# Vector-engine layer-norm helpers of the first stage: narrower `norm` signature and uniform waits in `prepare_apply`

A Trainium2 kernel in raw Bass, reviewed for correctness before it was run.

## The reference

~~~python
import numpy as np
import jax
import jax.numpy as jnp
def _softmax(x, axis=-1):
    return jax.nn.softmax(x, axis=axis)
def _gelu(x):
    return jax.nn.gelu(x, approximate=True)
def _silu(x):
    return jax.nn.silu(x)
def _sigmoid(x):
    return jax.nn.sigmoid(x)
def _layernorm(x, axis=-1, eps=1e-05):
    m = jnp.mean(x, axis=axis, keepdims=True)
    v = jnp.var(x, axis=axis, keepdims=True)
    return (x - m) / jnp.sqrt(v + eps)
def _scatter_add(tgt, idx, src, axis=0):
    return tgt.at[idx].add(src)
def _segment_sum(src, seg, n):
    return jax.ops.segment_sum(src, seg, n)
kernel_name = 'mk_flamingo_gated_d2_seqx_r4_66d0e7'
def setup_inputs(seed: int=0):
    np.random.seed(seed)
    _w = jnp.asarray
    def _rec_inputs():
        import jax
        import jax.numpy as jnp
        _rk = jax.random.key(seed)
        x = -0.0003929 + 0.9999 * jax.random.normal(jax.random.fold_in(_rk, 1), (16, 128, 1024), jnp.float32)
        _lenS = 128 - jax.random.randint(jax.random.fold_in(_rk, 7), (16,), 0, max(1, 128 // 4) + 1, jnp.int32)
        _lenS2 = 128 - jax.random.randint(jax.random.fold_in(_rk, 8), (16,), 0, max(1, 128 // 4) + 1, jnp.int32)
        _ctx_4096P = jax.random.normal(jax.random.fold_in(_rk, 11), (16, 16, 1024), jnp.float32)
        _ctx_4096c = jax.random.dirichlet(jax.random.fold_in(_rk, 511), 0.3 * jnp.ones((16,), jnp.float32), (16, 128))
        _ctx_4096t = jnp.einsum('bsk,bkd->bsd', _ctx_4096c, _ctx_4096P)
        _ctx_4096t = _ctx_4096t * jax.lax.rsqrt(jnp.mean(jnp.square(_ctx_4096t)) + 1e-12) * 0.953939
        ctx_4096 = 2.81802e-05 + 1.00001 * (_ctx_4096t + 0.3 * jax.random.normal(jax.random.fold_in(_rk, 611), (16, 128, 1024), jnp.float32))
        _validS = jnp.arange(128)[None, :] < _lenS[:, None]
        _validS2 = jnp.arange(128)[None, :] < _lenS2[:, None]
        _causal = jnp.tril(jnp.ones((128, 128), dtype=bool))
        mask_1x1xSxS2_bk0 = jnp.logical_not(jnp.broadcast_to(_validS2[0:1, None, None, :], (1, 1, 128, 128)))
        _g = jax.random.normal(jax.random.fold_in(_rk, 9001), (2, 2), jnp.float32)
        _g = jnp.sign(_g) * jnp.maximum(jnp.abs(_g), 1.0) + (_g == 0) * 1.0
        g_xattn = _g[0]
        g_ffn = _g[1]
        return (x, ctx_4096, mask_1x1xSxS2_bk0, g_xattn, g_ffn)
    x, ctx_4096, mask_1x1xSxS2_bk0, g_xattn, g_ffn = _rec_inputs()
    def _L0_xattn_setup():
        import jax, jax.numpy as jnp
        import numpy as np
        DIM = 128
        HEADS = 8
        DIM_HEAD = 64
        HIDDEN = HEADS * DIM_HEAD
        SCALE = DIM_HEAD ** (-0.5)
        key = jax.random.key(seed)
        ks = jax.random.split(key, 9)
        b, n = (8, 1024)
        std = 1.0 / np.sqrt(DIM)
        return {'q': jax.random.normal(ks[0], (b, DIM, n), jnp.float32), 'k': jax.random.normal(ks[1], (b, DIM, n), jnp.float32), 'v': jax.random.normal(ks[2], (b, DIM, n), jnp.float32), 'Wq': jax.random.normal(ks[3], (HIDDEN, DIM), jnp.float32) * std, 'Wk': jax.random.normal(ks[4], (HIDDEN, DIM), jnp.float32) * std, 'Wv': jax.random.normal(ks[5], (HIDDEN, DIM), jnp.float32) * std, 'Wo': jax.random.normal(ks[6], (DIM, HIDDEN), jnp.float32) * (1.0 / np.sqrt(HIDDEN)), 'bo': jax.random.normal(ks[7], (DIM,), jnp.float32) * 0.01, 'g': jnp.ones((1, DIM, 1), jnp.float32)}
    _L0_xattn_all = _L0_xattn_setup()
    _L0_xattn_in = {k: v for k, v in _L0_xattn_all.items() if k in ('Wq', 'Wk', 'Wv', 'Wo', 'bo', 'g')}
    del _L0_xattn_all
    def _L0_ffn_setup():
        import jax, jax.numpy as jnp
        import numpy as np
        E = 8
        R = 16
        TOP_K = 2
        SCALING = 32.0 / 16.0
        D_IN = 1024
        D_OUT = 1024
        key = jax.random.key(seed)
        ks = jax.random.split(key, 6)
        x = jax.random.normal(ks[0], (4, 512, D_IN), jnp.float32)
        Wb = jax.random.normal(ks[1], (D_OUT, D_IN), jnp.float32) * 0.02
        bias = jax.random.normal(ks[2], (D_OUT,), jnp.float32) * 0.02
        Wr = jax.random.normal(ks[3], (E, D_IN), jnp.float32) * 0.01
        A = jax.random.normal(ks[4], (E, R, D_IN), jnp.float32) * (1.0 / np.sqrt(D_IN))
        Bm = jax.random.normal(ks[5], (E, D_OUT, R), jnp.float32) * 0.01
        return {'x': x, 'Wb': Wb, 'bias': bias, 'Wr': Wr, 'A': A, 'Bm': Bm}
    _L0_ffn_all = _L0_ffn_setup()
    _L0_ffn_in = {k: v for k, v in _L0_ffn_all.items() if k in ('Wb', 'bias', 'Wr', 'A', 'Bm')}
    del _L0_ffn_all
    def _L1_xattn_setup():
        import jax, jax.numpy as jnp
        import numpy as np
        B, T, D_MODEL = (1, 512, 1024)
        NUM_Q_HEADS, NUM_KV_HEADS, KEY_SIZE = (32, 8, 128)
        ATTN_MULT = 0.08838834764831845
        MAX_ATTN_VAL = 30.0
        def rotate_half(x):
            x1, x2 = jnp.split(x, 2, axis=-1)
            return jnp.concatenate((-x2, x1), axis=-1)
        def apply_rope(x):
            b, t, h, d = x.shape
            exponents = jnp.arange(0, d, 2, dtype=jnp.float32)
            inv_freq = 1.0 / 10000.0 ** (exponents / d)
            pos = jnp.arange(t, dtype=jnp.float32)
            phase = pos[:, None] * inv_freq[None, :]
            phase = jnp.tile(phase, (1, 2))[None, :, None, :]
            return (x * jnp.cos(phase) + rotate_half(x) * jnp.sin(phase)).astype(x.dtype)
        key = jax.random.key(seed)
        ks = jax.random.split(key, 8)
        query = jax.random.normal(ks[0], (B, T, D_MODEL), dtype=jnp.float32)
        kk = jax.random.normal(ks[1], (B, T, D_MODEL), dtype=jnp.float32)
        vv = jax.random.normal(ks[2], (B, T, D_MODEL), dtype=jnp.float32)
        mask = jnp.tril(jnp.ones((T, T), dtype=bool))[None, None, :, :]
        s = 0.02
        Wq = jax.random.normal(ks[3], (D_MODEL, NUM_Q_HEADS * KEY_SIZE), dtype=jnp.float32) * s
        Wk = jax.random.normal(ks[4], (D_MODEL, NUM_KV_HEADS * KEY_SIZE), dtype=jnp.float32) * s
        Wv = jax.random.normal(ks[5], (D_MODEL, NUM_KV_HEADS * KEY_SIZE), dtype=jnp.float32) * s
        Wo = jax.random.normal(ks[6], (NUM_Q_HEADS * KEY_SIZE, D_MODEL), dtype=jnp.float32) * s
        return {'query': query, 'key': kk, 'value': vv, 'mask': mask, 'Wq': Wq, 'Wk': Wk, 'Wv': Wv, 'Wo': Wo}
    _L1_xattn_all = _L1_xattn_setup()
    _L1_xattn_in = {k: v for k, v in _L1_xattn_all.items() if k in ('Wq', 'Wk', 'Wv', 'Wo')}
    del _L1_xattn_all
    def _L1_ffn_setup():
        import jax, jax.numpy as jnp
        import numpy as np
        @jax.custom_vjp
        def ste_sign(w):
            return jnp.sign(w)
        def _ste_fwd(w):
            return (jnp.sign(w), w)
        def _ste_bwd(w, g):
            mask = ((w > -1) & (w < 1)).astype(g.dtype)
            return (g * mask,)
        ste_sign.defvjp(_ste_fwd, _ste_bwd)
        key = jax.random.key(seed)
        k = jax.random.split(key, 6)
        B, S, H, O, E = (4, 512, 1024, 1024, 8)
        return {'x': jax.random.normal(k[0], (B, S, H), dtype=jnp.float32), 'weight': jax.random.normal(k[1], (O, H), dtype=jnp.float32) * 0.02, 'bias': jax.random.normal(k[2], (O,), dtype=jnp.float32) * 0.02, 'gate_w': jax.random.normal(k[3], (E, H), dtype=jnp.float32) * 0.02, 'in_channel_scale': jax.random.normal(k[4], (E, H), dtype=jnp.float32), 'out_channel_scale': jax.random.normal(k[5], (E, O), dtype=jnp.float32)}
    _L1_ffn_all = _L1_ffn_setup()
    _L1_ffn_in = {k: v for k, v in _L1_ffn_all.items() if k in ('weight', 'bias', 'gate_w', 'in_channel_scale', 'out_channel_scale')}
    del _L1_ffn_all
    return {'x': x, 'ctx_4096': ctx_4096, 'mask_1x1xSxS2_bk0': mask_1x1xSxS2_bk0, 'g_xattn': g_xattn, 'g_ffn': g_ffn, 'L0_xattn_Wq': _L0_xattn_in['Wq'], 'L0_xattn_Wk': _L0_xattn_in['Wk'], 'L0_xattn_Wv': _L0_xattn_in['Wv'], 'L0_xattn_Wo': _L0_xattn_in['Wo'], 'L0_xattn_bo': _L0_xattn_in['bo'], 'L0_xattn_g': _L0_xattn_in['g'], 'L0_ffn_Wb': _L0_ffn_in['Wb'], 'L0_ffn_bias': _L0_ffn_in['bias'], 'L0_ffn_Wr': _L0_ffn_in['Wr'], 'L0_ffn_A': _L0_ffn_in['A'], 'L0_ffn_Bm': _L0_ffn_in['Bm'], 'L1_xattn_Wq': _L1_xattn_in['Wq'], 'L1_xattn_Wk': _L1_xattn_in['Wk'], 'L1_xattn_Wv': _L1_xattn_in['Wv'], 'L1_xattn_Wo': _L1_xattn_in['Wo'], 'L1_ffn_weight': _L1_ffn_in['weight'], 'L1_ffn_bias': _L1_ffn_in['bias'], 'L1_ffn_gate_w': _L1_ffn_in['gate_w'], 'L1_ffn_in_channel_scale': _L1_ffn_in['in_channel_scale'], 'L1_ffn_out_channel_scale': _L1_ffn_in['out_channel_scale']}
def reference(x, ctx_4096, mask_1x1xSxS2_bk0, g_xattn, g_ffn, L0_xattn_Wq, L0_xattn_Wk, L0_xattn_Wv, L0_xattn_Wo, L0_xattn_bo, L0_xattn_g, L0_ffn_Wb, L0_ffn_bias, L0_ffn_Wr, L0_ffn_A, L0_ffn_Bm, L1_xattn_Wq, L1_xattn_Wk, L1_xattn_Wv, L1_xattn_Wo, L1_ffn_weight, L1_ffn_bias, L1_ffn_gate_w, L1_ffn_in_channel_scale, L1_ffn_out_channel_scale):
    import jax
    import jax.numpy as jnp
    def _L0_xattn_ref(q, k, v, Wq, Wk, Wv, Wo, bo, g):
        import jax, jax.numpy as jnp
        import numpy as np
        DIM = 128
        HEADS = 8
        DIM_HEAD = 64
        HIDDEN = HEADS * DIM_HEAD
        SCALE = DIM_HEAD ** (-0.5)
        b = q.shape[0]
        qh = jnp.einsum('bcn,oc->bon', q, Wq).reshape(b, HEADS, DIM_HEAD, -1)
        kh = jnp.einsum('bcn,oc->bon', k, Wk).reshape(b, HEADS, DIM_HEAD, -1)
        vh = jnp.einsum('bcn,oc->bon', v, Wv).reshape(b, HEADS, DIM_HEAD, -1)
        qh = jax.nn.softmax(qh, axis=-2) * SCALE
        kh = jax.nn.softmax(kh, axis=-1)
        context = jnp.einsum('bhdn,bhen->bhde', kh, vh)
        out = jnp.einsum('bhde,bhdn->bhen', context, qh)
        out = out.reshape(b, HIDDEN, -1)
        out = jnp.einsum('bcn,oc->bon', out, Wo) + bo[None, :, None]
        norm = jnp.maximum(jnp.sqrt(jnp.sum(out * out, axis=1, keepdims=True)), 1e-12)
        return out / norm * g * np.sqrt(DIM)
    def _L0_ffn_ref(x, Wb, bias, Wr, A, Bm):
        import jax, jax.numpy as jnp
        import numpy as np
        E = 8
        R = 16
        TOP_K = 2
        SCALING = 32.0 / 16.0
        D_IN = 1024
        D_OUT = 1024
        xf = x.reshape(-1, x.shape[-1])
        T = xf.shape[0]
        logits = xf @ Wr.T
        probs = jax.nn.softmax(logits, axis=-1)
        topk_p, topk_i = jax.lax.top_k(probs, TOP_K)
        topk_p = topk_p / jnp.sum(topk_p, axis=-1, keepdims=True)
        w = jnp.zeros((T, E), xf.dtype).at[jnp.arange(T)[:, None], topk_i].add(topk_p)
        h = jnp.einsum('ti,eri->ter', xf, A)
        lora = jnp.einsum('ter,te,eor->to', h, w, Bm) * SCALING
        base = xf @ Wb.T + bias
        out = (base + lora).reshape(*x.shape[:-1], D_OUT)
        return out
    def _L1_xattn_ref(query, key, value, mask, Wq, Wk, Wv, Wo):
        import jax, jax.numpy as jnp
        import numpy as np
        B, T, D_MODEL = (1, 512, 1024)
        NUM_Q_HEADS, NUM_KV_HEADS, KEY_SIZE = (32, 8, 128)
        ATTN_MULT = 0.08838834764831845
        MAX_ATTN_VAL = 30.0
        def rotate_half(x):
            x1, x2 = jnp.split(x, 2, axis=-1)
            return jnp.concatenate((-x2, x1), axis=-1)
        def apply_rope(x):
            b, t, h, d = x.shape
            exponents = jnp.arange(0, d, 2, dtype=jnp.float32)
            inv_freq = 1.0 / 10000.0 ** (exponents / d)
            pos = jnp.arange(t, dtype=jnp.float32)
            phase = pos[:, None] * inv_freq[None, :]
            phase = jnp.tile(phase, (1, 2))[None, :, None, :]
            return (x * jnp.cos(phase) + rotate_half(x) * jnp.sin(phase)).astype(x.dtype)
        b, t, _ = query.shape
        d = KEY_SIZE
        h, kv_h = (NUM_Q_HEADS, NUM_KV_HEADS)
        g = h // kv_h
        q = (query @ Wq).reshape(b, t, h, d)
        k = (key @ Wk).reshape(b, t, kv_h, d)
        v = (value @ Wv).reshape(b, t, kv_h, d)
        q = apply_rope(q)
        k = apply_rope(k)
        q = q.reshape(b, t, kv_h, g, d)
        logits = jnp.einsum('btkgd,bTkd->bkgtT', q, k).astype(jnp.float32)
        logits = logits * ATTN_MULT
        logits = MAX_ATTN_VAL * jnp.tanh(logits / MAX_ATTN_VAL)
        m = mask[:, :, None, :, :]
        logits = jnp.where(m, logits, -1e+30)
        weights = jax.nn.softmax(logits, axis=-1).astype(query.dtype)
        attn = jnp.einsum('bkgtT,bTkd->btkgd', weights, v)
        attn = attn.reshape(b, t, h * d)
        return attn @ Wo
    def _L1_ffn_ref(x, weight, bias, gate_w, in_channel_scale, out_channel_scale):
        import jax, jax.numpy as jnp
        import numpy as np
        @jax.custom_vjp
        def ste_sign(w):
            return jnp.sign(w)
        def _ste_fwd(w):
            return (jnp.sign(w), w)
        def _ste_bwd(w, g):
            mask = ((w > -1) & (w < 1)).astype(g.dtype)
            return (g * mask,)
        ste_sign.defvjp(_ste_fwd, _ste_bwd)
        B, S, H = x.shape
        xf = x.reshape(-1, H)
        router_logits = xf @ gate_w.T
        routing = jax.nn.softmax(router_logits.astype(jnp.float32), axis=1).astype(x.dtype)
        in_scale = routing @ in_channel_scale
        out_scale = routing @ out_channel_scale
        wb = ste_sign(weight)
        out = xf * in_scale @ wb.T * out_scale + bias
        return out.reshape(B, S, -1)
    x = x + jnp.tanh(g_xattn[0]) * _L0_xattn_ref(_layernorm(x, axis=-1), ctx_4096, ctx_4096, L0_xattn_Wq, L0_xattn_Wk, L0_xattn_Wv, L0_xattn_Wo, L0_xattn_bo, L0_xattn_g)
    x = x + jnp.tanh(g_ffn[0]) * _L0_ffn_ref(_layernorm(x, axis=-1), L0_ffn_Wb, L0_ffn_bias, L0_ffn_Wr, L0_ffn_A, L0_ffn_Bm)
    x = x + jnp.tanh(g_xattn[1]) * _L1_xattn_ref(_layernorm(x, axis=-1), ctx_4096, ctx_4096, mask_1x1xSxS2_bk0, L1_xattn_Wq, L1_xattn_Wk, L1_xattn_Wv, L1_xattn_Wo)
    x = x + jnp.tanh(g_ffn[1]) * _L1_ffn_ref(_layernorm(x, axis=-1), L1_ffn_weight, L1_ffn_bias, L1_ffn_gate_w, L1_ffn_in_channel_scale, L1_ffn_out_channel_scale)
    return x
_drawn_inputs = setup_inputs
def setup_inputs(seed=0):
    import zlib
    import numpy as np
    out = dict(_drawn_inputs(seed))
    spreads = {'g_ffn': (-1.0, 0.2), 'L0_xattn_g': (1.0, 0.2)}
    factors = {'L0_ffn_bias': 3.999, 'L1_ffn_bias': 8.0}
    for name, (base, spread) in spreads.items():
        noise = np.random.default_rng([zlib.crc32(name.encode()), seed]).standard_normal(out[name].shape)
        drawn = base * np.exp(spread * noise) if base else spread * noise
        out[name] = jnp.asarray(drawn.astype(out[name].dtype))
    for name, factor in factors.items():
        out[name] = (out[name] * factor).astype(out[name].dtype)
    return out
~~~

## The kernel before

This version passed the check below.

Parts that the change does not touch are left out, as marked.

~~~python
from contextlib import ExitStack
import math
import numpy as np
import concourse.bass as bass
from concourse import mybir
F32 = mybir.dt.float32
F32R = mybir.dt.float32r
U8 = mybir.dt.uint8
U32 = mybir.dt.uint32
ALU = mybir.AluOpType
ACT = mybir.ActivationFunctionType
AX = mybir.AxisListType
P = 128
BANK = 512
FIRST = 1
BATCH, SEQ, DM = 16, 128, 1024
KT = DM // P
EPS = 1e-5
SPLIT = (("hi", "hi"), ("hi", "lo"), ("lo", "hi"))
def linear_attention_moe_stage(nc, x_in, c_in, WqT, WkT, Wv, WoT, bo, g_norm, gate_x, gate_f, WbT, bias, AT, WrT,
                               BmT, prio, x_out, xnT_out, ctxT_out):
    H, DH = 8, 64
    HID = H * DH
    MT = HID // P
    NE, R = 8, 16
    ER = NE * R
    with ExitStack() as ctx:
        def sb(name, shape, dt=F32):
            return ctx.enter_context(nc.sbuf_tensor("a_" + name, shape, dt))
        def ps(name, cols):
            return ctx.enter_context(nc.psum_tensor("ap_" + name, [P, cols], F32))
        def sem(name):
            return ctx.enter_context(nc.semaphore("a_" + name))
# ... lines 34 to 46 left out
        tgb = sb("tgb", [P, DM])
        x_sb = [sb(f"xin{i}", [P, DM]) for i in range(2)]
        c_sb = [sb(f"c{i}", [P, DM]) for i in range(2)]
        xn_f = sb("xn_f", [P, DM])
        xn, cc = pair("xn", [P, DM]), pair("cc", [P, DM])
        cT = sb("cT", [P, KT, P])
# ... lines 53 to 61 left out
        ss, rn = sb("ss", [P, KT]), sb("rn", [P, KT])
        t_sb = sb("t_sb", [P, DM])
        x1, x1b = sb("x1", [P, DM]), sb("x1b", [P, DM])
        sq = x1
        hT = sb("hT", [ER, P])
        xT_f = xn_f[:, :].rearrange("p (k t) -> p k t", k=KT)
        xT = pair("xT", [P, KT, P])
        h_sb = sb("h_sb", [P, ER])
        ex, rt, sel, tmp = (sb(n, [P, NE]) for n in ("ex", "rt", "sel", "tmp"))
        sm = sb("sm", [P, 8])
        x2 = sb("x2", [P, DM])
        x2T = sb("x2T", [P, KT, P])
        diag = x2T
        ln = {n: (sb(f"st_{n}", [P, 2, 6]), sb(f"mv_{n}", [P, 2]), sb(f"rs_{n}", [P, 1])) for n in ("x", "1", "2")}
        raw = [t_sb, x1, x1b, x2]
        p_k = ps("k", DM)
        p_tr = [ps("t0", BANK), ps("t1", BANK)]
# ... lines 79 to 81 left out
        names = """k_used const_in const_pool const_act w_hi w_lo avo_done in_hi in_lo tr_done tr_out k_proj kmax_done kexp krec_done q_proj qmax_done qsub qexp
            qsum_done qrec_done qnorm g_out w2_done w2_out out_done o_out sq_done
            ss_done ss_out ss_pow diag_done spread_done t_done x1_done x1b_done xT_hi xT_lo lora_done
            route_max route_exp route_step h_done h_turned hT_out y_done x2_done ctxT_st xnT_st x2_st
            ctxT_free xnT_free x2_free"""
        S = {n: sem(n) for n in names.split()}
# ... lines 88 to 90 left out
        LN = {n: {k: sem(f"ln_{n}_{k}") for k in ("moments", "rstd", "done")} for n in ("x", "1", "2")}
        ATT_UNITS = [("ctx", 0), ("ctx", 1)] + [("q", r) for r in range(KT)] + [("k", r) for r in range(KT)]
        FULL_UNITS = ([("ctx", 0), ("ctx", 1), ("q", 0), ("q", 1), ("q", 2), ("x", 0), ("x", 1)]
                      + [("q", r) for r in range(3, KT)] + [("k", r) for r in range(6)]
                      + [("n", 0), ("n", 1), ("k", 6), ("k", 7)])
        FFN_UNITS = [("x", 0), ("x", 1), ("n", 0), ("n", 1)]
        W_CHUNKS = KT + 2
        class Step:
            def __init__(self, s0, c, att, ffn, half):
                self.s, self.c, self.att, self.ffn = s0 + c, c, att, ffn
                self.par, self.half = c % 2, half
                self.units = FULL_UNITS if att and ffn else ATT_UNITS if att else FFN_UNITS
                self.tr0 = (s0 + (c - 1)) * len(FULL_UNITS) + len(ATT_UNITS) if ffn else 0
                self.fresh = not ffn
            def at(self, n, k):
                return self.s * n + k
# ... lines 107 to 119 left out
        def batch(view, i):
            return view[bass.ds(i, 1)].rearrange("o p n -> (o p) n") if not isinstance(i, int) else view[i]
        def tview(view, s):
            return view[bass.ds(s, 1)].rearrange("o p k t -> (o p) k t") if not isinstance(s, int) else view[s]
        def heads(t):
            return t.rearrange("p (h d) -> p h d", h=H)
# ... lines 126 to 128 left out
        def _(sp):
            for name in ("ctxT_free", "xnT_free", "x2_free"):
                sp.sem_inc(S[name], 1)
            small = ((bo_sb, bo), (gn, g_norm), (tgx, gate_x), (tgf, gate_f), (tgb, bias), (prio_sb, prio),
# ... lines 133 to 135 left out
                     (ke[0:DH, 1, :].rearrange("e (h c) -> e h c", h=H), WoT.rearrange("(h e) c -> e h c", e=DH)))
            for dst, src in small:
                sp.dma_start(dst if isinstance(dst, bass.AP) else dst[:, :], src).then_inc(S["const_in"], 16)
            for i in range(W_CHUNKS):
                if i >= 4:
                    sp.wait_ge(S["w_lo"], FIRST + i - 3)
                src = (WqT, WkT)[i] if i < 2 else WbT[(i - 2) * P:(i - 1) * P, :]
                sp.dma_start(raw[i % 4][:, 0:src.shape[1]], src).then_inc(w_land[i % 4], 16)
                if i < 2:
                    sp.dma_start(c_sb[i][:, :], c_in[i]).then_inc(c_land[i], 16)
                    sp.dma_start(x_sb[i][:, :], x_in[i]).then_inc(x_land[i], 16)
            def body(z):
                if z.att:
                    sp.wait_ge(S["tr_out"], FIRST + z.unit(("ctx", 1)) + 1)
                    sp.dma_start(tview(ctxT_out, z.s), cT[:, :, :]).then_inc(S["ctxT_st"], 16)
                if z.ffn and z.c != BATCH - 1 and z.c != BATCH:
                    sp.wait_ge(S["x1_done"], FIRST + z.s)
                    sp.dma_start(x_sb[1 - z.par][:, :], batch(x_in, z.s + 1)).then_inc(x_land[1 - z.par], 16)
                    sp.dma_start(c_sb[1 - z.par][:, :], batch(c_in, z.s + 1)).then_inc(c_land[1 - z.par], 16)
                if z.ffn:
                    sp.wait_ge(S["x2_done"], FIRST + z.s)
                    sp.dma_start(batch(x_out, z.s - 1), x2[:, :]).then_inc(S["x2_st"], 16)
                if z.att:
                    sp.wait_ge(S["ctxT_st"], z.s * 16 + 16)
# ... lines 160 to 171 left out
        def _(pool):
            for name in ("const_pool", "w_lo", "in_lo", "qnorm", "ss_pow",
                         "diag_done", "x1b_done", "xT_lo"):
                pool.sem_inc(S[name], 1)
            for n in LN:
                pool.sem_inc(LN[n]["rstd"], 1)
            def lo(part, src, view=lambda t: t):
                return nc.gpsimd.tensor_tensor(view(part["lo"][:, :]), src, view(part["hi"][:, :]).bitcast(F32),
                                               ALU.subtract)
            nc.gpsimd.memset(eps[:, :], EPS).then_inc(S["const_pool"], 1)
# ... lines 182 to 188 left out
            pool.wait_ge(S["const_act"], FIRST + 2)
            nc.gpsimd.tensor_scalar(tgb[:, :], tgb[:, :], tgf[:, 0:1], None, ALU.mult).then_inc(S["const_pool"], 1)
            nc.gpsimd.tensor_scalar(sc[:, :], tgx[:, :], gn[:, 0:1], math.sqrt(SEQ), ALU.mult, ALU.mult)\
                .then_inc(S["const_pool"], 1)
# ... lines 193 to 200 left out
            def rstd(n, b):
# ... lines 202 to 207 left out
                nc.gpsimd.tensor_tensor(rs[:, :], rs[:, :], half_neg[:, 0:1], ALU.pow).then_inc(sems["rstd"], 1)
            def prepare(b, par):
                rstd("x", b)
                pool.wait_ge(S["in_hi"], FIRST + 2 * b + 1)
                lo(cc, c_sb[par][:, :]).then_inc(S["in_lo"], 1)
                pool.wait_ge(S["in_hi"], FIRST + 2 * b + 2)
                lo(xn, xn_f[:, :]).then_inc(S["in_lo"], 1)
            prepare(0, 0)
            def body(z):
# ... lines 217 to 237 left out
                if z.ffn:
                    pool.wait_ge(S["x1_done"], FIRST + s)
                    nc.gpsimd.tensor_tensor(x1b[:, :], x1[:, :], tgb[:, :], ALU.add).then_inc(S["x1b_done"], 1)
                if z.att:
                    q_norm(3)
                    q_norm(4)
                if z.ffn:
                    pool.wait_ge(S["xT_hi"], FIRST + s)
                    nc.gpsimd.tensor_tensor(xT["lo"][:, :, :], xT_f[:, :, :], xT["hi"][:, :, :].bitcast(F32),
                                            ALU.subtract).then_inc(S["xT_lo"], 1)
                if z.att:
                    for r in range(5, KT):
# ... lines 250 to 252 left out
                if z.att and z.c != BATCH - 1:
                    prepare(s + 1, 1 - z.par)
            steps(pool, body)
        @block.scalar
        def _(act):
# ... lines 258 to 260 left out
            A = nc.scalar.activation
# ... lines 262 to 272 left out
            act.wait_ge(S["const_pool"], FIRST + 7)
            def prepare(b, par, half):
                act.wait_ge(c_land[par], 16 * half + 16)
                act.wait_ge(S["k_proj"], FIRST + b * MT)
                A(cc["hi"][:, :], c_sb[par][:, :], ACT.Copy).then_inc(S["in_hi"], 1)
                act.wait_ge(LN["x"]["done"], FIRST + b + 1)
                act.wait_ge(S["q_proj"], FIRST + b * KT)
                A(xn["hi"][:, :], xn_f[:, :], ACT.Copy).then_inc(S["in_hi"], 1)
            prepare(0, 0, 0)
            def body(z):
                s = z.s
                def copy_out(name):
                    kind, r = name
                    u = z.unit(name)
                    src = p_tr[u % 2 if isinstance(u, int) else z.units.index(name) % 2]
                    t3 = src[:, :].rearrange("p (k n) -> p k n", k=4)
                    dst = {"ctx": lambda: cT[:, 4 * r:4 * r + 4, :],
                           "q": lambda: qT[:, :, r * P:(r + 1) * P],
                           "k": lambda: keT[r % 2][:, :].rearrange("p (k n) -> p k n", k=4),
                           "x": lambda: xT_f[:, 4 * r:4 * r + 4, :],
                           "n": lambda: x2T[:, 4 * r:4 * r + 4, :]}[kind]()
                    act.wait_ge(S["tr_done"], FIRST + u + 1)
                    A(dst, t3, ACT.Copy).then_inc(S["tr_out"], 1)
                def k_exp(m):
                    act.wait_ge(S["kmax_done"], FIRST + z.at(MT, m + 1))
# ... lines 298 to 308 left out
                for r in range(KT):
# ... lines 310 to 317 left out
                    if z.ffn and r == 4:
                        act.wait_ge(S["lora_done"], FIRST + s - 1)
                        act.wait_ge(S["xT_lo"], FIRST + s - 1)
                        act.wait_ge(S["in_lo"], FIRST + (z.at(2, 2) if z.att else 2 * s))
                        copy_out(("x", 0))
                        copy_out(("x", 1))
                        act.wait_ge(S["tr_out"], FIRST + z.unit(("x", 1)) + 1)
                        act.wait_ge(S["y_done"], FIRST + s - 1)
                        A(xT["hi"][:, :, :], xT_f[:, :, :], ACT.Copy).then_inc(S["xT_hi"], 1)
                    if z.ffn and r == 5:
                        act.wait_ge(S["route_max"], FIRST + s)
                        A(ex[:, :], p_g[:, ER:ER + NE], ACT.Exp, bias=sm[:, 0:1]).then_inc(S["route_exp"], 1)
                if z.att:
                    copy_out(("q", KT - 2))
                    copy_out(("q", KT - 1))
                    for r in range(6):
                        act.wait_ge(S["k_used"], FIRST + z.at(KT, max(r - 1, 0)))
                        copy_out(("k", r))
                if z.ffn:
                    act.wait_ge(S["xnT_free"], FIRST + s - 1)
                    copy_out(("n", 0))
                    copy_out(("n", 1))
                if z.att:
                    for r in range(6, KT):
                        act.wait_ge(S["k_used"], FIRST + z.at(KT, r - 1))
                        copy_out(("k", r))
                    if z.c != BATCH - 1:
                        prepare(s + 1, 1 - z.par, z.half + (1 if z.par else 0))
                    act.wait_ge(S["k_used"], FIRST + z.at(KT, KT))
                    A(g_sb[:, :], p_g[:, :], ACT.Copy).then_inc(S["g_out"], 1)
                    act.wait_ge(S["out_done"], FIRST + s + 1)
                    act.wait_ge(LN["1"]["done"], FIRST + s)
                    act.wait_ge(S["x1b_done"], FIRST + s)
                    A(sq[:, :], p_k[:, :], ACT.Square, bias=bo_sb[:, 0:1]).then_inc(S["sq_done"], 1)
                    act.wait_ge(S["t_done"], FIRST + s)
                    A(o_sb[:, :], p_k[:, :], ACT.Identity, bias=bo_sb[:, 0:1]).then_inc(S["o_out"], 1)
            steps(act, body)
        @block.vector
        def _(dve):
            for name in ("kmax_done", "qmax_done", "qsub", "qsum_done", "qrec_done", "ss_out", "t_done", "x1_done",
                         "route_max", "route_step", "h_done", "hT_out", "krec_done", "x2_done", "w2_out"):
                dve.sem_inc(S[name], 1)
            for n in LN:
                for k in ("moments", "done"):
                    dve.sem_inc(LN[n][k], 1)
            V = nc.vector
            def norm(n, src, dst, b, free):
                st, mv, rs = ln[n]
                sems = LN[n]
                dve.wait_ge(sems["moments"], FIRST + 4 * b)
                for h in range(2):
                    V.bn_stats(st[:, h, :], src[:, h * BANK:(h + 1) * BANK]).then_inc(sems["moments"], 1)
                dve.wait_ge(sems["moments"], FIRST + 4 * b + 2)
                dve.wait_ge(sems["done"], FIRST + b)
                dve.sem_inc(sems["moments"], 1)
                V.bn_aggr(mv[:, :], st[:, :, :]).then_inc(sems["moments"], 1)
            def norm_apply(n, src, dst, b):
                st, mv, rs = ln[n]
                dve.wait_ge(LN[n]["rstd"], FIRST + 2 * b + 2)
                V.tensor_scalar(dst[:, :], src[:, :], mv[:, 0:1], rs[:, 0:1], ALU.subtract, ALU.mult)\
                    .then_inc(LN[n]["done"], 1)
            def prepare(b, par, half):
                dve.wait_ge(x_land[par], 16 * half + 16)
                norm("x", x_sb[par], xn_f, b, None)
            def prepare_apply(b, par, ffn=0):
                dve.wait_ge(S["in_lo"], FIRST + 2 * b)
                if not isinstance(ffn, int) or ffn > 0:
                    dve.wait_ge(S["xT_lo"], FIRST + ffn)
                    dve.wait_ge(S["lora_done"], FIRST + ffn)
                norm_apply("x", x_sb[par], xn_f, b)
            prepare(0, 0, 0)
            prepare_apply(0, 0)
            def body(z):
                s = z.s
                def k_max(m):
                    dve.wait_ge(S["k_proj"], FIRST + z.at(MT, m + 1))
                    dve.wait_ge(S["kexp"], FIRST + z.at(MT, m))
                    V.tensor_reduce(kneg[:, m:m + 1], p_k[:, :], AX.X, ALU.max, negate=True)\
                        .then_inc(S["kmax_done"], 1)
                def q_shift(r):
                    dve.wait_ge(S["q_proj"], FIRST + z.at(KT, r + 1))
                    dve.wait_ge(S["qsub"], FIRST + z.at(KT, r))
                    V.tensor_reduce(qmax[:, :], heads(p_q[:, :]), AX.X, ALU.max).then_inc(S["qmax_done"], 1)
                    dve.wait_ge(S["qmax_done"], FIRST + z.at(KT, r + 1))
                    if r >= 4:
                        dve.wait_ge(S["tr_done"], FIRST + z.unit(("q", r - 4)) + 1)
                    V.tensor_tensor(heads(qs[r % 4][:, :]), heads(p_q[:, :]), spread(qmax[:, :], DH), ALU.subtract)\
                        .then_inc(S["qsub"], 1)
                def q_total(r):
                    dve.wait_ge(S["qexp"], FIRST + z.at(KT, r + 1))
                    dve.wait_ge(S["qrec_done"], FIRST + z.at(KT, r))
                    V.tensor_reduce(qsum[:, :], heads(qs[r % 4][:, :]), AX.X, ALU.add).then_inc(S["qsum_done"], 1)
                    dve.wait_ge(S["qsum_done"], FIRST + z.at(KT, r + 1))
                    dve.wait_ge(S["qnorm"], FIRST + z.at(KT, max(r - 1, 0)))
                    V.reciprocal(qrec[r % 2][:, :], qsum[:, :]).then_inc(S["qrec_done"], 1)
                def tiny(k):
                    dve.wait_ge(S["route_step"], FIRST + z.before(13, k))
                for r in range(KT):
                    if z.att:
                        if r % 2 == 0:
                            k_max(r // 2)
                    if z.ffn and r == 0:
                        dve.wait_ge(S["ss_done"], FIRST + s)
                        dve.wait_ge(S["ss_pow"], FIRST + s - 1)
                        V.tensor_scalar(ss[:, :], p_g[:, 0:KT], 1e-24, None, ALU.max).then_inc(S["ss_out"], 1)
                    if z.att:
                        q_shift(r)
                        if r >= 1:
                            q_total(r - 1)
                    if z.ffn and r == 1:
                        dve.wait_ge(S["spread_done"], FIRST + s)
                        dve.wait_ge(S["o_out"], FIRST + s)
                        dve.wait_ge(S["x1_done"], FIRST + s - 1)
                        V.scalar_tensor_tensor(out=t_sb[:, :], in0=o_sb[:, :], scalar=sc[:, 0:1], in1=p_y[:, :],
                                               op0=ALU.mult, op1=ALU.mult).then_inc(S["t_done"], 1)
                        dve.wait_ge(S["t_done"], FIRST + s)
                        V.tensor_tensor(x1[:, :], x_sb[1 - z.par][:, :], t_sb[:, :], ALU.add)\
                            .then_inc(S["x1_done"], 1)
                    if z.ffn and r == 2:
                        dve.wait_ge(S["x1_done"], FIRST + s)
                        norm("1", x1, t_sb, s - 1, None)
                    if z.ffn and r == 3:
                        norm_apply("1", x1, t_sb, s - 1)
                    if z.ffn and r == 5:
                        dve.wait_ge(S["lora_done"], FIRST + s)
                        tiny(0)
                        V.tensor_reduce(sm[:, 0:1], p_g[:, ER:ER + NE], AX.X, ALU.max, negate=True)\
                            .then_inc(S["route_max"], 1)
                        dve.wait_ge(S["route_exp"], FIRST + s)
                        V.tensor_reduce(sm[:, 1:2], ex[:, :], AX.X, ALU.max).then_inc(S["route_step"], 1)
                        tiny(1)
                        V.scalar_tensor_tensor(out=tmp[:, :], in0=ex[:, :], scalar=sm[:, 1:2], in1=prio_sb[:, :],
                                               op0=ALU.is_equal, op1=ALU.mult).then_inc(S["route_step"], 1)
                        tiny(2)
                        V.tensor_reduce(sm[:, 2:3], tmp[:, :], AX.X, ALU.max).then_inc(S["route_step"], 1)
                        tiny(3)
                        V.tensor_scalar(sel[:, :], prio_sb[:, :], sm[:, 2:3], None, ALU.is_equal)\
                            .then_inc(S["route_step"], 1)
                        tiny(4)
                        V.scalar_tensor_tensor(out=rt[:, :], in0=sel[:, :], scalar=-4.0, in1=ex[:, :],
                                               op0=ALU.mult, op1=ALU.add).then_inc(S["route_step"], 1)
                        tiny(5)
                        V.tensor_reduce(sm[:, 3:4], rt[:, :], AX.X, ALU.max).then_inc(S["route_step"], 1)
                        tiny(6)
                        V.scalar_tensor_tensor(out=tmp[:, :], in0=rt[:, :], scalar=sm[:, 3:4], in1=prio_sb[:, :],
                                               op0=ALU.is_equal, op1=ALU.mult).then_inc(S["route_step"], 1)
                        tiny(7)
                        V.tensor_reduce(sm[:, 4:5], tmp[:, :], AX.X, ALU.max).then_inc(S["route_step"], 1)
                        tiny(8)
                        V.scalar_tensor_tensor(out=sel[:, :], in0=prio_sb[:, :], scalar=sm[:, 4:5], in1=sel[:, :],
                                               op0=ALU.is_equal, op1=ALU.add).then_inc(S["route_step"], 1)
                        V.tensor_tensor(sm[:, 5:6], sm[:, 1:2], sm[:, 3:4], ALU.add).then_inc(S["route_step"], 1)
                        tiny(10)
                        V.reciprocal(sm[:, 6:7], sm[:, 5:6]).then_inc(S["route_step"], 1)
                        V.tensor_tensor(rt[:, :], ex[:, :], sel[:, :], ALU.mult).then_inc(S["route_step"], 1)
                        tiny(12)
                        V.tensor_scalar(rt[:, :], rt[:, :], sm[:, 6:7], 2.0, ALU.mult, ALU.mult)\
                            .then_inc(S["route_step"], 1)
                        tiny(13)
                        dve.wait_ge(S["h_turned"], FIRST + s - 1)
                        V.tensor_tensor(h_sb[:, :].rearrange("p (e r) -> p e r", e=NE),
                                        p_g[:, 0:ER].rearrange("p (e r) -> p e r", e=NE), spread(rt[:, :], R),
                                        ALU.mult).then_inc(S["h_done"], 1)
                    if z.ffn and r == 6:
                        dve.wait_ge(S["h_turned"], FIRST + s)
                        dve.wait_ge(S["y_done"], FIRST + s - 1)
                        V.tensor_copy(hT[:, :], p_g[:, 2 * P:3 * P]).then_inc(S["hT_out"], 1)
                if z.att:
                    q_total(KT - 1)
                    dve.wait_ge(S["w2_out"], FIRST + s)
                    dve.wait_ge(S["kexp"], FIRST + z.at(MT, MT))
                    V.reciprocal(krec[:, :], ksum[:, :]).then_inc(S["krec_done"], 1)
                if z.ffn:
                    dve.wait_ge(S["y_done"], FIRST + s)
                    dve.wait_ge(S["x1b_done"], FIRST + s)
                    dve.wait_ge(S["x2_free"], FIRST + s - 1)
                    V.scalar_tensor_tensor(out=x2[:, :], in0=p_y[:, :], scalar=tgf[:, 0:1], in1=x1b[:, :],
                                           op0=ALU.mult, op1=ALU.add).then_inc(S["x2_done"], 1)
                    dve.wait_ge(S["x2_done"], FIRST + s)
                    norm("2", x2, t_sb, s - 1, None)
                    norm_apply("2", x2, t_sb, s - 1)
                if z.att:
                    if z.c != BATCH - 1:
                        prepare(s + 1, 1 - z.par, z.half + (1 if z.par else 0))
                        prepare_apply(s + 1, 1 - z.par, s)
                    dve.wait_ge(S["krec_done"], FIRST + s + 1)
                    dve.wait_ge(S["w2_done"], FIRST + s + 1)
                    V.scalar_tensor_tensor(out=w2[:, :, :], in0=p_g[:, :].rearrange("p (m o) -> p m o", m=MT),
                                           scalar=DH ** -0.5, in1=spread(krec[:, :], P), op0=ALU.mult, op1=ALU.mult)\
                        .then_inc(S["w2_out"], 1)
            steps(dve, body)
        @block.tensor
        def _(pe):
            for name in ("avo_done", "tr_done", "k_proj", "q_proj", "k_used", "ss_done", "spread_done", "lora_done",
                         "h_turned", "y_done", "w2_done", "out_done"):
                pe.sem_inc(S[name], 1)
            M, T = nc.tensor.matmul, nc.tensor.transpose
            pe.wait_ge(S["const_pool"], FIRST + 5)
            pe.wait_ge(S["const_in"], 16 * 11)
            for h in range(H):
                mm = M(p_k[:, h * P:(h + 1) * P], ke[0:DH, 0, h * P:(h + 1) * P], ke[0:DH, 1, h * P:(h + 1) * P],
                       start=True, stop=True)
            mm.then_inc(S["avo_done"], 1)
            pe.wait_ge(S["const_act"], FIRST + 3)
            def body(z):
                s = z.s
                def turn(name):
                    kind, r = name
                    i = z.units.index(name)
                    u = z.unit(name)
                    if not (z.fresh and i < 2):
                        pe.wait_ge(S["tr_out"], FIRST + u - 1)
                    for m in range(4):
                        k = 4 * r + m
                        src = {"ctx": lambda: c_sb[z.par][:, k * P:(k + 1) * P],
                               "q": lambda: qs[r % 4][:, m * P:(m + 1) * P],
                               "k": lambda: ke[:, m, r * P:(r + 1) * P],
                               "x": lambda: t_sb[:, k * P:(k + 1) * P],
                               "n": lambda: t_sb[:, k * P:(k + 1) * P]}[kind]()
                        mm = T(p_tr[i % 2][:, m * P:(m + 1) * P], src, ident[:, :])
                    mm.then_inc(S["tr_done"], 1)
                def k_project(m):
# ... lines 540 to 566 left out
                if z.att:
                    pe.wait_ge(c_land[z.par], 16 * z.half + 16)
                    turn(("ctx", 0))
                    turn(("ctx", 1))
                for r in range(KT):
# ... lines 572 to 596 left out
                    if z.ffn and r == 5:
                        pe.wait_ge(S["tr_out"], FIRST + z.unit(("x", 1)) + 1)
                        pe.wait_ge(S["ss_out"], FIRST + s)
                        for k in range(KT):
                            mm = M(p_g[:, 0:ER + NE], xT_f[:, k, :], ar[:, k, :], start=(k == 0), stop=(k == KT - 1))
                        mm.then_inc(S["lora_done"], 1)
                        pe.wait_ge(S["t_done"], FIRST + s)
                    if z.ffn and r == 6:
                        pe.wait_ge(S["xT_lo"], FIRST + s)
                        base(range(0, 3))
                        pe.wait_ge(S["h_done"], FIRST + s)
# ... lines 608 to 651 left out
def gqa_stage(nc, x_in, xnT, ctxT, mask, gate, Wq, Wk, Wv, Wo, cos_t, sin_t, x_out):
    HD, NH, NKV = 128, 32, 8
    G = NH // NKV
    NB = BANK // SEQ
    NGRP = BATCH // NB
    CAP = 30.0
    SCALE = 0.08838834764831845 / CAP
    NR = 1 + G
    NU = NB * (DM // BANK)
    HALVES = 2
    with ExitStack() as ctx:
        def sb(name, shape, dt=F32):
            return ctx.enter_context(nc.sbuf_tensor("g_" + name, shape, dt))
        def ps(name):
            return ctx.enter_context(nc.psum_tensor("gp_" + name, [P, BANK], F32))
        def sem(name):
            return ctx.enter_context(nc.semaphore("g_" + name))
# ... lines 669 to 676 left out
        with ExitStack() as given_back:
            parts = {n: {"raw": given_back.enter_context(nc.sbuf_tensor(f"g_{n}_raw", shape, F32))}
# ... lines 679 to 724 left out
        class Step:
            def __init__(self, g, j, first=False, group_start=False, group_end=False, last=False):
                self.g, self.j, self.n = g, j, g * NKV + j
                self.first, self.last = first, last
                self.group_start = group_start and not first
                self.group_end = group_end and not last
                self.j_next = 0 if group_end else j + 1
                self.res_group = g - 1 if self.group_start else g
# ... lines 733 to 762 left out
        def _(sp):
            def load_halves(name, buf, src):
                for i in range(HALVES):
                    sp.dma_start(half(name, i)(buf["raw"]), half(name, i)(src)).then_inc(land[name][i], 16)
            def load_acts(name, buf, src, g):
                for b in range(NB):
                    sp.dma_start(buf["raw"][:, :, bcols(b)], one(src, g * NB + b))\
                        .then_inc(land[name][b // 2], 16)
            def load_wkv(src, j):
                sp.dma_start(wkv["raw"][:, :, :], one(src, j)).then_inc(wkv_land, 16)
            for dst, src in ((cos_k, cos_t), (sin_k, sin_t), (m8, mask), (tg, gate)):
                sp.dma_start(dst[:, :], src).then_inc(const_in, 16)
            load_wkv(Wk_v, 0)
            load_acts("cx", cx, ctxT, 0)
# ... lines 777 to 781 left out
            def body(z):
                n = z.n
                if not z.last:
                    sp.wait_ge(qk_proj, FIRST + n * NR + NR)
                    if z.group_end:
# ... lines 787 to 796 left out
                if z.group_start:
                    sp.wait_ge(y_added, FIRST + n * NU)
                    sp.dma_start(one(res_dst, z.g - 1), res[:, :, :]).then_inc(res_out, 16)
                if not z.last:
                    sp.wait_ge(qk_proj, FIRST + (n + 1) * NR + 1)
                    load_wkv(Wv_v, z.j_next)
# ... lines 803 to 812 left out
        def _(pool):
# ... lines 814 to 832 left out
            def rotated(n, i):
                buf, view = (k, lambda t: t[:, :]) if i == 0 else (q, lambda t: t[:, i - 1, :])
                pool.wait_ge(rot_mul, FIRST + n * NR + i + 1)
                dst = view(buf["raw"])
                nc.gpsimd.tensor_tensor(dst, dst, rot_b[:, :], ALU.add).then_inc(rot_done, 1)
                pool.wait_ge(rot_hi, FIRST + n * NR + i + 1)
                subtract_hi(nc.gpsimd, buf, view).then_inc(rot_lo, 1)
# ... lines 840 to 843 left out
            def body(z):
# ... lines 845 to 858 left out
                attn_split(2)
                if not z.last:
                    wq_split(n + 1)
                attn_split(3)
                for i, pieces in enumerate(((0,), (1, 2), (3,), (), ())):
                    if not z.last:
                        rotated(n + 1, i)
                    for m in pieces:
# ... lines 867 to 869 left out
        def _(act):
# ... lines 871 to 873 left out
            A = nc.scalar.activation
# ... lines 875 to 904 left out
            def body(z):
# ... lines 906 to 929 left out
                softmax_hi(1)
                if not z.last:
                    wkv_round(2 * n + 3)
                    if z.group_end:
# ... lines 934 to 957 left out
        def _(dve):
# ... lines 959 to 961 left out
            V = nc.vector
# ... lines 963 to 966 left out
            dve.wait_ge(const_pe, FIRST + 2)
            V.tensor_scalar(empty, p_s[0][:, 0:SEQ], 0.5, None, ALU.is_lt).then_inc(const_dve, 1)
            V.tensor_scalar(sees, p_s[0][:, 0:SEQ], 0.5, None, ALU.is_ge).then_inc(const_dve, 1)
            dve.wait_ge(const_dve, FIRST + 4)
            V.tensor_tensor(keep[:, :], keep[:, :], empty, ALU.add).then_inc(const_dve, 1)
# ... lines 972 to 1077 left out
        def _(pe):
            for done in (const_pe, qk_proj, v_proj, v_turned, s_done, sum_done, pv_done, y_done):
                pe.sem_inc(done, 1)
            M, T = nc.tensor.matmul, nc.tensor.transpose
# ... lines 1082 to 1177 left out
def sign_ffn_stage(nc, x_in, gate, signW, bias, gate_wT, in_scale, out_scale, x_out):
    NE = 8
    with ExitStack() as ctx:
        def sb(name, shape, dt=F32):
            return ctx.enter_context(nc.sbuf_tensor("f_" + name, shape, dt))
        def ps(name, cols):
            return ctx.enter_context(nc.psum_tensor("fp_" + name, [P, cols], F32))
        def sem(name):
            return ctx.enter_context(nc.semaphore("f_" + name))
# ... lines 1187 to 1243 left out
        QUADS = BATCH // 4
        @block.sync
        def _(sp):
# ... lines 1247 to 1252 left out
            for i in range(4):
                sp.dma_start(x_sb[i][:, :], x_in[i]).then_inc(x_in_s[i], 16)
            for k in range(KT):
                if k >= 2:
                    sp.wait_ge(w_ready, FIRST + k - 1)
                sp.dma_start(w_raw[k % 2][:, :], signW[k * P:(k + 1) * P, :]).then_inc(w_in[k % 2], 16)
            def step(q, c, more):
# ... lines 1260 to 1263 left out
                if more:
                    sp.wait_ge(xb_done, FIRST + q * 4 + c + 1)
                    sp.dma_start(x_sb[c][:, :], batch(x_in, q * 4 + c + 4)).then_inc(x_in_s[c], 16)
            with sp.Fori(0, QUADS - 1) as q:
                for c in range(4):
# ... lines 1269 to 1274 left out
        def _(pool):
# ... lines 1276 to 1284 left out
            pool.wait_ge(const_in, 80)
            nc.gpsimd.tensor_scalar(tgb[:, :], tgb[:, :], tg[:, 0:1], None, ALU.mult).then_inc(const_pool, 1)
            pool.wait_ge(const_pool, FIRST + 5)
            def norm(q, c):
                b = q * 4 + c
                pool.wait_ge(moments, FIRST + 4 * b + 4)
# ... lines 1291 to 1294 left out
            def scale(q, c):
# ... lines 1296 to 1300 left out
                pool.wait_ge(out_ready, FIRST + q * 4 + max(c - 1, 0))
                nc.gpsimd.tensor_tensor(xb[i][:, :], x_sb[c % 4][:, :], tgb[:, :], ALU.add).then_inc(xb_done, 1)
            def finish(q, c):
                b, i = q * 4 + c, c % 2
# ... lines 1305 to 1357 left out
        def _(dve):
            for done in (moments, xn_done, route_steps, rT_out, xs_done, y_done):
                dve.sem_inc(done, 1)
            def norm(q, c):
                b, i = q * 4 + c, c % 2
                x = x_sb[c % 4]
# ... lines 1364 to 1375 left out
            def route(q, c):
# ... lines 1377 to 1383 left out
                dve.wait_ge(route_steps, FIRST + 3 * b + 2)
                nc.vector.tensor_scalar(rt[:, :], rt[:, :], small[:, 2:3], None, ALU.mult).then_inc(route_steps, 1)
                dve.wait_ge(rt_turned, FIRST + b + 1)
                nc.vector.tensor_copy(rT[:, :], p_l[0:NE, P:2 * P]).then_inc(rT_out, 1)
# ... lines 1388 to 1490 left out
def flamingo_layers(nc, a, out):
    def scratch(name, shape):
        return nc.dram_tensor(name, shape, F32, kind="Internal").ap()
# ... lines 1494 to 1509 left out
def kernel(**inputs):
# ... lines 1511 to 1534 left out
    for name, a in laid_out.items():
        a = np.ascontiguousarray(a)
        arrays[f"in_{name}"] = a
        args[name] = nc.dram_tensor(f"in_{name}", a.shape, mybir.dt.from_np(a.dtype), kind="ExternalInput").ap()
    out = nc.dram_tensor("out_x", (BATCH, SEQ, DM), F32, kind="ExternalOutput").ap()
# ... lines 1540 to 1543 left out
~~~

## The change

The edit tidies the Vector engine's layer-norm helpers in the linear-attention and MoE stage. `norm` only gathers moments, so it drops the destination and the spare argument that it never used, and its three callers follow. `prepare_apply` now always waits on `xT_lo` and `lora_done` at `FIRST + ffn` instead of choosing at build time. Both semaphores start at `FIRST`, so a count of zero FFN steps is already a valid wait.

~~~diff
--- before.py
+++ after.py
@@ -360,9 +360,9 @@
             for n in LN:
                 for k in ("moments", "done"):
                     dve.sem_inc(LN[n][k], 1)
             V = nc.vector
-            def norm(n, src, dst, b, free):
+            def norm(n, src, b):
                 st, mv, rs = ln[n]
                 sems = LN[n]
                 dve.wait_ge(sems["moments"], FIRST + 4 * b)
                 for h in range(2):
@@ -377,14 +377,13 @@
                 V.tensor_scalar(dst[:, :], src[:, :], mv[:, 0:1], rs[:, 0:1], ALU.subtract, ALU.mult)\
                     .then_inc(LN[n]["done"], 1)
             def prepare(b, par, half):
                 dve.wait_ge(x_land[par], 16 * half + 16)
-                norm("x", x_sb[par], xn_f, b, None)
+                norm("x", x_sb[par], b)
             def prepare_apply(b, par, ffn=0):
                 dve.wait_ge(S["in_lo"], FIRST + 2 * b)
-                if not isinstance(ffn, int) or ffn > 0:
-                    dve.wait_ge(S["xT_lo"], FIRST + ffn)
-                    dve.wait_ge(S["lora_done"], FIRST + ffn)
+                dve.wait_ge(S["xT_lo"], FIRST + ffn)
+                dve.wait_ge(S["lora_done"], FIRST + ffn)
                 norm_apply("x", x_sb[par], xn_f, b)
             prepare(0, 0, 0)
             prepare_apply(0, 0)
             def body(z):
@@ -434,9 +433,9 @@
                         V.tensor_tensor(x1[:, :], x_sb[1 - z.par][:, :], t_sb[:, :], ALU.add)\
                             .then_inc(S["x1_done"], 1)
                     if z.ffn and r == 2:
                         dve.wait_ge(S["x1_done"], FIRST + s)
-                        norm("1", x1, t_sb, s - 1, None)
+                        norm("1", x1, s - 1)
                     if z.ffn and r == 3:
                         norm_apply("1", x1, t_sb, s - 1)
                     if z.ffn and r == 5:
                         dve.wait_ge(S["lora_done"], FIRST + s)
@@ -493,9 +492,9 @@
                     dve.wait_ge(S["x2_free"], FIRST + s - 1)
                     V.scalar_tensor_tensor(out=x2[:, :], in0=p_y[:, :], scalar=tgf[:, 0:1], in1=x1b[:, :],
                                            op0=ALU.mult, op1=ALU.add).then_inc(S["x2_done"], 1)
                     dve.wait_ge(S["x2_done"], FIRST + s)
-                    norm("2", x2, t_sb, s - 1, None)
+                    norm("2", x2, s - 1)
                     norm_apply("2", x2, t_sb, s - 1)
                 if z.att:
                     if z.c != BATCH - 1:
                         prepare(s + 1, 1 - z.par, z.half + (1 if z.par else 0))
~~~

## The check

The check is the build for the chip, then a run in the instruction-level simulator with its race detector on. The run must end, and the outputs must be finite and agree with the reference within bounds. The ways it can end:

A. it passes
B. a data race: two accesses to the same memory (SBUF, PSUM or DRAM) that nothing orders, a PSUM bank conflict among them
C. a semaphore race: a wait that different increments can meet, or an increment or clear that is not ordered with a wait and can change what the wait sees
D. deadlock or hang: instructions wait on each other for ever, whether the build finds the cycle, the simulator stops, or the run times out
E. NaN or inf turns up in an output or on the way
F. wrong values: finite, but they differ from the reference by more than the check allows
G. a read of memory that was never written or still holds another tile's data, or an access out of bounds
H. the build refuses the kernel: no space, an operand or instruction that the hardware rules do not allow, or a check of the builder such as low-precision accumulation
I. the chip stops the program with an error

## The review, before the run

**New waits at zero (highest risk).** The old guard emitted the two waits only when `ffn` was a loop value or a positive integer. The loop trips therefore keep the code they had. New waits appear in two places: the prologue call `prepare_apply(0, 0)` and step 0, where `z.s` is the integer 0. Both now wait for `xT_lo >= 1` and `lora_done >= 1`.

A semaphore with no opening increment would hang here.
- `xT_lo` is in the gpsimd list `"diag_done", "x1b_done", "xT_lo"`, which gets `pool.sem_inc(S[name], 1)` before any wait of that engine.
- `lora_done` is in the tensor list `"ss_done", "spread_done", "lora_done"`, which gets `pe.sem_inc(S[name], 1)` before `pe.wait_ge(S["const_pool"], ...)`.

Neither increment depends on the Vector engine, so no cycle is possible. The second suspicion, a seed missing from its list, is closed.

**Counts.** `xT_lo` goes to 1 at the seed and rises by one per FFN step. At step s it reaches 1 + s, through `.then_inc(S["xT_lo"], 1)`. `lora_done` rises the same way, from the last matmul of the `r == 5` group. The Vector waits are 1 in the prologue, 1 at step 0, then 1 + s up to s = 14. Step 15 skips the call through `z.c != BATCH - 1`. No wait asks for a later step's increment.

**Semaphore race.** Each of the two semaphores is raised by one engine only, in program order, so value 1 can only come from the seed. Later increments keep a `>=` wait true. The earlier version already waits for the same value on both: `act.wait_ge(S["lora_done"], FIRST + s - 1)` and `act.wait_ge(S["xT_lo"], FIRST + s - 1)` at s = 1. The prologue's `in_lo` wait at `FIRST + 0` has the same form on the Vector engine itself.

**Buffer `xn_f`, which is also `xT_f`.** The Vector engine writes it in `norm_apply("x", ...)`.
- Its readers as `xn_f` are the Scalar copy and the gpsimd subtraction, covered by `in_lo` at `FIRST + 2 * b`. For b = 1 that is 3, after both subtractions of batch 0.
- Its readers as `xT_f` are the split (`xT_hi`, then `xT_lo`) and the router/LoRA matmuls (`lora_done`). The waits at `FIRST + s` still cover them on every FFN trip.
- At step 0 there is no FFN reader, so a wait at the seed is enough.

**Signature of `norm`.** The body uses `st`, `mv`, `sems`, `src` and `b`; it never read `dst` or `free`. All three callers changed: `norm("x", x_sb[par], b)`, `norm("1", x1, s - 1)` and `norm("2", x2, s - 1)`. The third position is now `b` in each. The helper is local to the Vector block, and the `norm(q, c)` functions in `sign_ffn_stage` are separate.

**Same-engine ordering.** The Trainium skill's page "VectorE: DVE Perf Modes" says that back-to-back Vector instructions do not make a read after write safe. The waits on `moments` at `FIRST + 4 * b + 2` and on `done` are unchanged, and so is the `rstd` wait before the apply.

**Safe, one line each.**
- PSUM: no bank, matmul flag or reader changed.
- Shapes and dtypes: no operand changed.
- Uninitialised reads: bn_stats input still waits on `x_land`, `x1_done` or `x2_done`.
- Numerics: arithmetic and its order are identical.
- Race detector: the edit only adds waits, so every ordering of the passing version remains.
- Build: two plain immediate waits are emitted at each of two places; no memory or semaphore is added.

The place that deserves the least trust is the pair of waits at step 0 and in the prologue, because it rests entirely on the opening increments, which both exist.

Chances: A 96%, B 0.5%, C 1%, D 1%, E 0.2%, F 0.4%, G 0.2%, H 0.5%, I 0.2%.

Forecast: A

## The result

The version passed the check.

## Why

The edit has two parts. One removes arguments that were never used. The other adds two waits where the old guard in `prepare_apply` left them out. Added waits take no ordering away, so the new ways to fail are a wait that is never met, a wait that the wrong increment can meet, or a caller left in the old form.

**The waits at zero.** The prologue calls `prepare_apply(0, 0)`, so `ffn` is 0 and both waits ask for `FIRST + 0`, which is 1. The gpsimd block opens with a list ending in `"diag_done", "x1b_done", "xT_lo"` and runs `pool.sem_inc(S[name], 1)` over it. The tensor block opens with a list that holds `"lora_done"` and runs `pe.sem_inc(S[name], 1)`. Both loops stand before the first wait of their engines, so the two 1s arrive whatever the Vector engine does. The attention-only step 0 asks for the same values.

**The slip that would hang.** Suppose the prologue had asked for `FIRST + ffn + 1`. The Vector engine would then stop before the first `norm_apply("x", ...)`. The real increments of `xT_lo` and `lora_done` come only under `z.ffn`. The Scalar engine reaches the copies that feed them after `act.wait_ge(S["in_lo"], ...)`. That count needs `lo(xn, xn_f[:, :])`, which waits through `in_hi` for `LN["x"]["done"]`, and the Vector engine has raised it no further than its seed. Either of these two names missing from its seed list would leave its first wait at 1 unmet in the same way.

**Later trips.** At step s, `prepare_apply(s + 1, 1 - z.par, s)` asks for 1 + s. The seed gives one, and each FFN step from 1 to s gives one more, so the value asked for is complete within step s. The Vector engine has already passed `dve.wait_ge(S["lora_done"], FIRST + s)` at `r == 5` of that step. These trips also carried the waits before the change.

**Semaphore race.** In the lines shown, `xT_lo` rises only on gpsimd and `lora_done` only on the tensor engine. The waits are lower bounds on counts that no printed line lowers. The earlier version already waited for the value 1 on both, through `act.wait_ge(S["xT_lo"], FIRST + s - 1)` and its twin on `lora_done` at s = 1.

**The buffer `xn_f`.** `xT_f` is a view of the same bytes, so `norm_apply("x", ...)` must follow both kinds of reader. `dve.wait_ge(S["in_lo"], FIRST + 2 * b)` covers the split of the previous batch: for b = 1 it asks for 3, the seed plus two subtractions. The waits on `xT_lo` and `lora_done` cover the FFN readers that are printed. Before the first FFN step there is no such reader, so the seed is enough there.

**The signature.** `norm` uses only `n`, `src` and `b`. All three callers moved together, each with the batch index third. A call left in the five-argument form would have failed in Python while the kernel was being built.

**What is not settled.** The driver that turns `z.s` into a plain integer or a loop value is left out. So the number of waits really added at step 0 rests on inference, though either reading gives the same requirement. No run shows whether the FFN trips need these two waits, or whether other waits already order the buffer. That case is not run.

## On a chip

No chip run is shown. The added waits rest on opening increments in the code and depend on no timing. The stage's arithmetic is a separate question: the Trainium skill's page "ScalarE: Activation LUTs" reports `Exp` measured on trn2 off by up to 165 units in the last place for inputs in [1,2), and nothing shown says whether the simulator reproduces that.

## The review in hindsight

The forecast was right. The deciding step was to trace the two new waits to their seeds, ending in "Neither increment depends on the Vector engine, so no cycle is possible." That closed the main way in which an added wait can fail. The line "the edit only adds waits, so every ordering of the passing version remains" then closed the data races, and hangs and semaphore races were argued separately, as they must be.

One statement went a little past the printed code: that two waits "are emitted at each of two places" assumes `z.s` is the integer 0 at step 0, and the step driver is left out. It does no harm. If `z.s` were a loop value there, the old guard would already have emitted the waits.

## What to carry to other kernels

When a build-time guard around a wait is removed, work out the value asked for on the trips that used to skip it, and find the increment that supplies it. That increment must not depend on anything that the waiting engine does after the wait; a seed at the head of another engine's block meets this. Added waits keep the old ordering but can still hang, so check progress apart from races. When a helper loses arguments, check every caller's positions.
